# A change to a kernel

A Trainium2 kernel in raw Bass. Each change is traced through the code before it is run; then its result is given, and at the end why.

## The inputs

From the reference program:

~~~python
kernel_name = 'mk_gnn_resnorm_d1_gnn_r32_82b123'
~~~

The reference program's inputs, by name, type and shape:

~~~text
x: float32 [50000, 160]
src: int32 [50000]
dst: int32 [50000]
edge_attr_4: float32 [50000, 4]
edge_attr_8: float32 [50000, 8]
node_vec1: float32 [50000, 1]
L0_gnn_sc_w0: float32 [64, 64]
L0_gnn_sc_w1: float32 [32, 32]
L0_gnn_lin1_w0: float32 [64, 64]
L0_gnn_lin1_w1: float32 [32, 32]
L0_gnn_fc_w1: float32 [8, 64]
L0_gnn_fc_w2: float32 [64, 192]
L0_gnn_lin2_w0: float32 [96, 64]
L0_gnn_lin2_w1: float32 [96, 32]
L0_gnn_lin3_w: float32 [96, 1]
~~~

## The kernel

This version passes the check below. Parts that the changes do not touch are left out, as marked.

~~~python
import concourse.bass as bass
from concourse import mybir
from contextlib import ExitStack
import math
import numpy as np
P = 128
NS, NV, MU = 64, 96, 32
ROW = NS + NV
ROWA = ROW + 1
NW = 2 * NS + 2 * MU
OUTW = ROWA + MU
G = 4
SPARE = 8
EPS = 1e-5
NEIGHBORS = 16.0
UNROLL = 4
class Step:
    def __init__(self, i, c):
        self.i, self.c = i, c
        self.n = c if i is None else i * UNROLL + c
    def __add__(self, d):
        return Step(self.i, self.c + d)
    def slot(self, slots=2):
        return self.c % slots
    def round(self, slots=2):
        return self.c // slots if self.i is None else self.i * (UNROLL // slots) + self.c // slots
    def within(self, count):
        return self.i is not None or 0 <= self.c < count
def wait(eng, sem, count):
    if not isinstance(count, int) or count > 0:
        eng.wait_ge(sem, count)
def software_pipeline(eng, first, last, fill, drain, step):
    count = max(drain - fill + 1, 0) // UNROLL
    for k in range(first, fill):
        step(Step(None, k))
    if count:
        with eng.Fori(0, count, 1) as i:
            for u in range(UNROLL):
                step(Step(i, fill + u))
    for k in range(fill + UNROLL * count, last + 1):
        step(Step(None, k))
def gnn_program(nc, xa, src, dst, dst_rows, ea4, ea8t, fc_w1, fc_w2, lin1_s, lin1_v, lin2_a, lin2_b,
                sc_s, sc_v, ident, later, acc, out):
    fp32, i32 = mybir.dt.float32, mybir.dt.int32
    ALU, ACT = mybir.AluOpType, mybir.ActivationFunctionType
    NT = dst.shape[1]
    NPAIR = NT // 2
    NG = NT // G
    NODES = NT * P
# ... lines 50 to 52 left out
    with ExitStack() as ctx:
        def sb(name, shape, dt=fp32):
            return ctx.enter_context(nc.sbuf_tensor(name, shape, dt))
        def ps(name):
            return ctx.enter_context(nc.psum_tensor(name, [P, 512], fp32))
        def sem(name):
            return ctx.enter_context(nc.semaphore(name))
        ident_sb = sb("ident_sb", [P, P])
        later_sb = sb("later_sb", [P, 2 * P])
        fc_w1_sb = sb("fc_w1_sb", [8, NS])
        fc_w2_sb = sb("fc_w2_sb", [P, NW])
        lin1_s_sb = sb("lin1_s_sb", [P, NS])
        lin1_v_sb = sb("lin1_v_sb", [NV, NV])
        lin2_a_sb = sb("lin2_a_sb", [P, NS + 1 + MU])
        lin2_b_sb = sb("lin2_b_sb", [P, OUTW])
        sc_s_sb = sb("sc_s_sb", [P, NS])
        sc_v_sb = sb("sc_v_sb", [NV, NV])
        half_pi = sb("half_pi", [P, 1])
        minus_half = sb("minus_half", [P, G])
        dst_i = sb("dst_i", [P, NT], i32)
        dst_f = sb("dst_f", [P, NT])
        spare_row = sb("spare_row", [P, NT], i32)
        to_spare = sb("to_spare", [P, NT])
        ea4_sb = sb("ea4_sb", [P, NT, 4])
        zeros = sb("zeros", [P, SPARE * ROWA])
        src_sb = sb("src_sb", [P, UNROLL, 2], i32)
        x_sb = sb("x_sb", [P, UNROLL, 2, ROWA])
# ... lines 80 to 90 left out
        vq_sb = sb("vq_sb", [P, 2, MU, 3])
        feat_sb = sb("feat_sb", [P, UNROLL, 2, OUTW])
        same_sb = sb("same_sb", [P, 2, 3, P])
        junk_sb = sb("junk_sb", [P, 3, P])
        later_cnt = sb("later_cnt", [P, 2, 2])
        shift_sb = sb("shift_sb", [P, 2, 2])
        row_sb = sb("row_sb", [P, UNROLL, 2], i32)
        comb_sb = sb("comb_sb", [P, UNROLL, 2, ROWA])
        xn_sb = sb("xn_sb", [P, UNROLL, G, ROWA])
        cs_sb = sb("cs_sb", [P, UNROLL, G, ROWA])
        xnt_sb = sb("xnt_sb", [P, 2, 2, 4 * P])
        y_sb = sb("y_sb", [P, UNROLL, G, ROW])
        ang = sb("ang", [P, 2, G])
        turns = sb("turns", [P, 2, G])
        red = sb("red", [P, 2, G])
        redabs = sb("redabs", [P, 2, G])
        trig = sb("trig", [P, 2, 2, G])
# ... lines 108 to 111 left out
        rstd = sb("rstd", [P, UNROLL, G])
        minus_mean = sb("minus_mean", [P, G])
        shift = sb("shift", [P, UNROLL, G])
        XT, Z, F, PT, OUT, COMB = (ps(n) for n in ("XT", "Z", "F", "PT", "OUT", "COMB"))
        W = ctx.enter_context(nc.psum_tensor("W", [P, 2, 512], fp32))
        xnt_banks = ((XT, PT), (F, Z))
        sc_banks = ((W[:, 0, :], W[:, 1, :]), (OUT, COMB))
        consts = sem("consts")
        idx_in = sem("idx_in")
        zeroed_tile = sem("zeroed_tile")
        acc_zeroed = sem("acc_zeroed")
        prep = sem("prep")
        weights_scaled = sem("weights_scaled")
        gathered = [sem(f"gathered{s}") for s in range(UNROLL)]
        src_in = [sem(f"src_in{s}") for s in range(UNROLL)]
        e8_in = [sem(f"e8_in{s}") for s in range(UNROLL)]
        dstrow_in = [sem(f"dstrow_in{s}") for s in range(UNROLL)]
        scattered = [sem(f"scattered{j}") for j in range(2)]
        xt_ready, z_ready, f_ready, w_ready = sem("xt_ready"), sem("z_ready"), sem("f_ready"), sem("w_ready")
        prodt_ready, out_ready, comb_ready = sem("prodt_ready"), sem("out_ready"), sem("comb_ready")
        h_done, xt_copied, f_copied, pt_copied = sem("h_done"), sem("xt_copied"), sem("f_copied"), sem("pt_copied")
        out_copied, comb_copied = sem("out_copied"), sem("comb_copied")
        q_done, prod_done, feat_done = sem("q_done"), sem("prod_done"), sem("feat_done")
        same_done, row_done = sem("same_done"), sem("row_done")
        tm_done, ts_done, vq_done, cnt_done, spare_done = (sem(n) for n in ("tm_done", "ts_done", "vq_done", "cnt_done", "spare_done"))
        xn_in = [sem(f"xn_in{s}") for s in range(UNROLL)]
        acc_in = [sem(f"acc_in{s}") for s in range(UNROLL)]
        stored = [sem(f"stored{s}") for s in range(UNROLL)]
        xnt_ready, xnt_copied, sc_ready = sem("xnt_ready"), sem("xnt_copied"), sem("sc_ready")
        red_done, abs_done, trig_done = sem("red_done"), sem("abs_done"), sem("trig_done")
        mv_done, eps_done, rstd_done, norm_done = (sem(n) for n in ("mv_done", "eps_done", "rstd_done", "norm_done"))
        pool_passed, dve_passed, sp_passed = sem("pool_passed"), sem("dve_passed"), sem("sp_passed")
        ang_chain = sem("ang_chain")
        y_chain = sem("y_chain")
        stat_chain = sem("stat_chain")
        triga_done = sem("triga_done")
        shift_done = sem("shift_done")
        block = ctx.enter_context(nc.Block())
        N_CONSTS = 10
        @block.sync
        def _(sp):
            for to, frm in ((ident_sb, ident), (later_sb, later), (fc_w1_sb, fc_w1), (fc_w2_sb, fc_w2),
                            (lin1_s_sb, lin1_s), (lin1_v_sb, lin1_v), (lin2_a_sb, lin2_a),
                            (lin2_b_sb, lin2_b), (sc_s_sb, sc_s), (sc_v_sb, sc_v)):
                sp.dma_start(to[:, :], frm).then_inc(consts, 16)
            sp.wait_ge(zeroed_tile, 1)
            reps = acc.shape[0] // (SPARE * P)
            sp.dma_start(acc.rearrange("(p r k) c -> p r (k c)", p=P, k=SPARE),
                         zeros[:, :].rearrange("p (r c) -> p r c", r=1).to_broadcast([P, reps, SPARE * ROWA])
                         ).then_inc(acc_zeroed, 16)
            def load(k):
                wait(sp, gathered[k.slot(UNROLL)], k.round(UNROLL) * 32)
                sp.sem_inc(sp_passed, 1)
                sp.dma_start(src_sb[:, k.slot(UNROLL), :], src[k.n, :, :]).then_inc(src_in[k.slot(UNROLL)], 16)
                wait(sp, z_ready, (k + (1 - UNROLL)).n)
                sp.sem_inc(sp_passed, 1)
                sp.dma_start(e8_sb[:, k.slot(UNROLL), :], ea8t[k.n, :, :]).then_inc(e8_in[k.slot(UNROLL)], 16)
                wait(sp, same_done, (k + (1 - UNROLL)).n)
                sp.sem_inc(sp_passed, 1)
                sp.dma_start(dstrow_sb[:, k.slot(UNROLL), :, :],
                             dst_rows[k.n, :, :].rearrange("(o j) e -> o j e", o=1).to_broadcast([P, 2, P])
                             ).then_inc(dstrow_in[k.slot(UNROLL)], 16)
            software_pipeline(sp, 0, NPAIR - 1, UNROLL, NPAIR - 1, load)
            def load_nodes(g, first=False):
                wait(sp, y_chain, (g + (1 - UNROLL)).n * (2 * G))
                sp.sem_inc(sp_passed, 1)
                sp.dma_start(xn_sb[:, g.slot(UNROLL), :, :], xa_g[g.n, :, :]).then_inc(xn_in[g.slot(UNROLL)], 16)
                if first:
                    sp.wait_ge(scattered[0], 16 * NPAIR)
                    sp.wait_ge(scattered[1], 16 * NPAIR)
                sp.dma_start(cs_sb[:, g.slot(UNROLL), :, :], acc_g[g.n, :, :]).then_inc(acc_in[g.slot(UNROLL)], 16)
            load_nodes(Step(None, 0), first=True)
            software_pipeline(sp, 1, NG - 1, UNROLL, NG - 1, load_nodes)
        @block.gpsimd
        def _(pool):
            pool.memset(zeros[:, :], 0.0).then_inc(zeroed_tile, 1)
            pool.memset(half_pi[:, :], math.pi / 2).then_inc(prep, 1)
            pool.memset(minus_half[:, :], -0.5).then_inc(prep, 1)
            pool.iota(spare_row[:, :], pattern=[[0, NPAIR], [P, 2]], base=NODES, channel_multiplier=1).then_inc(prep, 1)
            def step(k):
                s = k + -4
                if s.within(NPAIR):
                    if s.i is None and s.c == 0:
                        pool.wait_ge(acc_zeroed, 16)
                    pool.wait_ge(comb_copied, (s + 1).n)
                    pool.wait_ge(row_done, (s + 1).n)
                    for j in range(2):
                        wait(pool, scattered[j], s.n * 16)
                    pool.sem_inc(pool_passed, 1)
                    for j in range(2):
                        pool.indirect_dma_start(
                            out=acc, out_offset=bass.IndirectOffsetOnAxis(ap=row_sb[:, s.slot(UNROLL), j:j + 1], axis=0),
                            in_=comb_sb[:, s.slot(UNROLL), j, :], in_offset=None, compute_op=ALU.add,
                        ).then_inc(scattered[j], 16)
                g = k + 3
                if g.within(NPAIR):
                    wait(pool, xt_ready, (g + (1 - UNROLL)).n)
                    wait(pool, q_done, (g + (1 - UNROLL)).n)
                    wait(pool, src_in[g.slot(UNROLL)], (g.round(UNROLL) + 1) * 16)
                    pool.sem_inc(pool_passed, 1)
                    for j in range(2):
                        pool.indirect_dma_start(
                            out=x_sb[:, g.slot(UNROLL), j, :], out_offset=None, in_=xa,
                            in_offset=bass.IndirectOffsetOnAxis(ap=src_sb[:, g.slot(UNROLL), j:j + 1], axis=0),
                        ).then_inc(gathered[g.slot(UNROLL)], 16)
            software_pipeline(pool, -3, NPAIR + 3, 4, NPAIR - 4, step)
            def node_step(k):
                pool.wait_ge(mv_done, (k + 1).n)
                wait(pool, shift_done, k.n)
                wait(pool, norm_done, (k + (1 - UNROLL)).n)
                pool.sem_inc(pool_passed, 1)
                s = k.slot(UNROLL)
                pool.tensor_scalar(vareps[:, :], meanvar[:, s, :, 1], EPS, None, ALU.add).then_inc(eps_done, 1)
                pool.tensor_scalar(minus_mean[:, :], meanvar[:, s, :, 0], -1.0, None, ALU.mult)
                pool.wait_ge(eps_done, (k + 1).n)
                pool.tensor_tensor(out=rstd[:, s, :], in0=vareps[:, :], in1=minus_half[:, :],
                                   op=ALU.pow).then_inc(rstd_done, 1)
                pool.wait_ge(rstd_done, (k + 1).n)
                pool.tensor_tensor(out=shift[:, s, :], in0=minus_mean[:, :], in1=rstd[:, s, :],
                                   op=ALU.mult).then_inc(shift_done, 1)
            software_pipeline(pool, 0, NG - 1, UNROLL, NG - 1, node_step)
        @block.tensor
        def _(pe):
            pe.wait_ge(consts, 16 * N_CONSTS)
            pe.wait_ge(weights_scaled, 1)
            def step(k):
                e = k + -4
                if e.within(NPAIR):
                    pe.wait_ge(feat_done, (e + 1).n)
                    pe.wait_ge(same_done, (e + 1).n)
                    wait(pe, comb_copied, e.n)
                    for j, b, f, start in ((0, 0, 0, True), (1, 1, 0, True), (1, 2, 1, False)):
                        last = nc.tensor.matmul(COMB[:, j * ROWA:(j + 1) * ROWA], same_sb[:, e.slot(), b, :],
                                                feat_sb[:, e.slot(UNROLL), f, 0:ROWA], start=start, stop=j == 0 or not start)
                    last.then_inc(comb_ready, 1)
                d = k + -2
                if d.within(NPAIR):
                    pe.wait_ge(pt_copied, (d + 1).n)
                    wait(pe, out_copied, d.n)
                    for j in range(2):
                        o = j * OUTW
                        nc.tensor.matmul(OUT[:, o:o + OUTW], pt_sb[:, d.slot(), (2 + j) * P:(3 + j) * P],
                                         lin2_b_sb[:, :], start=True, stop=False)
                        last = nc.tensor.matmul(OUT[:, o + NV:o + OUTW], pt_sb[:, d.slot(), j * P:(j + 1) * P],
                                                lin2_a_sb[:, :], start=False, stop=True)
                    last.then_inc(out_ready, 1)
                c = k + -1
                if c.within(NPAIR):
                    pe.wait_ge(prod_done, (c + 1).n)
                    wait(pe, pt_copied, c.n)
                    for j in range(2):
                        nc.tensor.transpose(PT[:, j * P:(j + 1) * P], pa_sb[:, c.slot(), j, :], ident_sb[:, :])
                    for j in range(2):
                        last = nc.tensor.transpose(PT[:, (2 + j) * P:(3 + j) * P], pb_sb[:, c.slot(), j, :], ident_sb[:, :])
                    last.then_inc(prodt_ready, 1)
                if k.within(NPAIR):
                    pe.wait_ge(xt_copied, (k + 1).n)
                    wait(pe, f_copied, k.n)
                    for j in range(2):
                        nc.tensor.matmul(F[:, j * ROW:j * ROW + NS], xt_sb[NS:P, k.slot(), (2 + j) * P:(3 + j) * P],
                                         lin1_s_sb[NS:P, :], start=True, stop=True)
                        last = nc.tensor.matmul(F[:, j * ROW + NS:(j + 1) * ROW],
                                                xt_sb[0:NV, k.slot(), j * P:(j + 1) * P],
                                                lin1_v_sb[:, :], start=True, stop=True)
                    last.then_inc(f_ready, 1)
                    pe.wait_ge(h_done, (k + 1).n)
                    wait(pe, prod_done, k.n)
                    for j in range(2):
                        last = nc.tensor.matmul(W[:, j, 0:NW], h_sb[j * NS:(j + 1) * NS, k.slot(), :],
                                                fc_w2_sb[j * NS:(j + 1) * NS, :], start=True, stop=True)
                    last.then_inc(w_ready, 1)
                a = k + 1
                if a.within(NPAIR):
                    wait(pe, e8_in[a.slot(UNROLL)], (a.round(UNROLL) + 1) * 16)
                    wait(pe, h_done, a.n)
                    for j in range(2):
                        last = nc.tensor.matmul(Z[j * NS:(j + 1) * NS, 0:P], fc_w1_sb[:, :],
                                                e8_sb[:, a.slot(UNROLL), j * P:(j + 1) * P], start=True, stop=True)
                    last.then_inc(z_ready, 1)
                    wait(pe, gathered[a.slot(UNROLL)], (a.round(UNROLL) + 1) * 32)
                    wait(pe, xt_copied, a.n)
                    for j in range(2):
                        nc.tensor.transpose(XT[:, j * P:(j + 1) * P], x_sb[:, a.slot(UNROLL), j, 0:P], ident_sb[:, :])
                        last = nc.tensor.transpose(XT[:, (2 + j) * P:(3 + j) * P], x_sb[:, a.slot(UNROLL), j, ROW - P:ROW], ident_sb[:, :])
                    last.then_inc(xt_ready, 1)
            software_pipeline(pe, -1, NPAIR + 3, 4, NPAIR - 2, step)
            pe.wait_ge(xt_copied, NPAIR)
            pe.wait_ge(pt_copied, NPAIR)
            pe.wait_ge(prod_done, NPAIR)
            pe.wait_ge(comb_copied, NPAIR)
            def node_step(k):
                if k.within(NG):
                    pe.wait_ge(xnt_copied, (k + 1).n)
                    wait(pe, y_chain, (k + -1).n * (2 * G))
                    for j in range(G):
                        bank = sc_banks[k.slot()][j // 2]
                        o = j % 2 * ROW
                        nc.tensor.matmul(bank[:, o:o + NV], xnt_sb[0:NV, k.slot(), j // 2, (j % 2) * P:(1 + j % 2) * P],
                                         sc_v_sb[:, :], start=True, stop=True)
                        last = nc.tensor.matmul(bank[:, o + NV:o + ROW], xnt_sb[NS:P, k.slot(), j // 2, (2 + j % 2) * P:(3 + j % 2) * P],
                                                sc_s_sb[NS:P, :], start=True, stop=True)
                    last.then_inc(sc_ready, 1)
                a = k + 1
                if a.within(NG):
                    wait(pe, xn_in[a.slot(UNROLL)], (a.round(UNROLL) + 1) * 16)
                    wait(pe, xnt_copied, (a + -1).n)
                    for b in range(2):
                        bank = xnt_banks[a.slot()][b]
                        for j in range(2):
                            nc.tensor.transpose(bank[:, j * P:(j + 1) * P], xn_sb[:, a.slot(UNROLL), 2 * b + j, 0:P], ident_sb[:, :])
                            last = nc.tensor.transpose(bank[:, (2 + j) * P:(3 + j) * P],
                                                       xn_sb[:, a.slot(UNROLL), 2 * b + j, ROW - P:ROW], ident_sb[:, :])
                    last.then_inc(xnt_ready, 1)
            software_pipeline(pe, -1, NG - 1, 1, NG - 2, node_step)
        @block.scalar
        def _(act):
            act.dma_start(dst_i[:, :], dst).then_inc(idx_in, 16)
            act.dma_start(ea4_sb[:, :, :], ea4).then_inc(idx_in, 16)
            def step(k):
                e = k + -4
                if e.within(NPAIR):
                    act.wait_ge(comb_ready, (e + 1).n)
                    for j in range(2):
                        wait(act, scattered[j], (e + (1 - UNROLL)).n * 16)
                    nc.scalar.copy(comb_sb[:, e.slot(UNROLL), :, :], COMB[:, 0:2 * ROWA].rearrange("p (j c) -> p j c", j=2)
                                   ).then_inc(comb_copied, 1)
                d = k + -2
                if d.within(NPAIR):
                    act.wait_ge(out_ready, (d + 1).n)
                    wait(act, comb_ready, (d + (1 - UNROLL)).n)
                    nc.scalar.copy(feat_sb[:, d.slot(UNROLL), :, :], OUT[:, 0:2 * OUTW].rearrange("p (j c) -> p j c", j=2)
                                   ).then_inc(out_copied, 1)
                c = k + -1
                if c.within(NPAIR):
                    act.wait_ge(prodt_ready, (c + 1).n)
                    wait(act, out_ready, (c + -1).n)
                    nc.scalar.copy(pt_sb[:, c.slot(), :], PT[:, :]).then_inc(pt_copied, 1)
                if k.within(NPAIR):
                    act.wait_ge(f_ready, (k + 1).n)
                    wait(act, prod_done, (k + -1).n)
                    nc.scalar.copy(f_sb[:, k.slot(), :, :], F[:, 0:2 * ROW].rearrange("p (j c) -> p j c", j=2)
                                   ).then_inc(f_copied, 1)
                a = k + 1
                if a.within(NPAIR):
                    act.wait_ge(z_ready, (a + 1).n)
                    wait(act, w_ready, (a + -1).n)
                    nc.scalar.activation(h_sb[:, a.slot(), :], Z[:, 0:P], ACT.Silu, scale=1.0 / math.sqrt(8.0)
                                         ).then_inc(h_done, 1)
                    act.wait_ge(xt_ready, (a + 1).n)
                    nc.scalar.copy(xt_sb[:, a.slot(), :], XT[:, :]).then_inc(xt_copied, 1)
            software_pipeline(act, -1, NPAIR + 3, 7, NPAIR - 2, step)
            act.wait_ge(prep, 3)
            def node_step(k):
                a = k + 1
                if a.within(NG):
                    act.wait_ge(red_done, (a + 1).n)
                    wait(act, triga_done, (a + -1).n)
                    nc.scalar.activation(redabs[:, a.slot(), :], red[:, a.slot(), :], ACT.Abs).then_inc(abs_done, 1)
                    nc.scalar.activation(trig[:, a.slot(), 1, :], red[:, a.slot(), :], ACT.Sin)
                    act.wait_ge(abs_done, (a + 1).n)
                    nc.scalar.activation(trig[:, a.slot(), 0, :], redabs[:, a.slot(), :], ACT.Sin,
                                         bias=half_pi[:, :], scale=-1.0).then_inc(trig_done, 1)
                    act.wait_ge(xnt_ready, (a + 1).n)
                    wait(act, sc_ready, (a + -1).n)
                    for b in range(2):
                        last = nc.scalar.copy(xnt_sb[:, a.slot(), b, :], xnt_banks[a.slot()][b][:, :])
                    last.then_inc(xnt_copied, 1)
                s = k + -2
                if s.within(NG):
                    act.wait_ge(shift_done, (s + 1).n)
                    t = s.slot(UNROLL)
                    for j in range(G):
                        last = nc.scalar.activation(y_sb[:, t, j, :], y_sb[:, t, j, :], ACT.Identity,
                                                    bias=shift[:, t, j:j + 1], scale=rstd[:, t, j:j + 1])
                    last.then_inc(norm_done, 1)
                    act.wait_ge(norm_done, (s + 1).n)
                    act.dma_start(out_g[s.n, :, :], y_sb[:, t, :, :]).then_inc(stored[t], 16)
            software_pipeline(act, -1, NG + 1, 2, NG - 2, node_step)
            for s in range(UNROLL):
                act.wait_ge(stored[s], 16 * len(range(s, NG, UNROLL)))
        @block.vector
        def _(dve):
            dve.wait_ge(consts, 16 * N_CONSTS)
            s64, s32 = 1.0 / math.sqrt(NS), 1.0 / math.sqrt(MU)
            s96 = 1.0 / math.sqrt(NS + MU) / math.sqrt(NEIGHBORS)
            for w, s in ((fc_w2_sb, s64), (lin1_s_sb, s64), (lin1_v_sb, s32), (sc_s_sb, s64), (sc_v_sb, s32),
                         (lin2_a_sb, s96), (lin2_b_sb, s96)):
                last = nc.vector.tensor_scalar(w[:, :], w[:, :], s, None, ALU.mult)
            last.then_inc(ang_chain, 1)
            dve.wait_ge(ang_chain, 1)
            nc.vector.tensor_scalar(lin2_a_sb[0:NS, NS:NS + 1], lin2_a_sb[0:NS, NS:NS + 1], 0.1, None, ALU.mult)
            nc.vector.tensor_scalar(lin2_b_sb[NV:P, :], lin2_b_sb[NV:P, :], 1.0 / math.sqrt(3.0), None,
# ... lines 404 to 407 left out
            dve.wait_ge(idx_in, 32)
            nc.vector.tensor_copy(dst_f[:, :], dst_i[:, :]).then_inc(ang_chain, 1)
            dve.wait_ge(ang_chain, 3)
            dve.wait_ge(prep, 3)
            nc.vector.tensor_tensor(to_spare[:, :], spare_row[:, :], dst_f[:, :], ALU.subtract).then_inc(ang_chain, 1)
            dve.wait_ge(ang_chain, 4)
            def step(k):
                d = k + -3
                if d.within(NPAIR):
# ... lines 417 to 430 left out
                    nc.vector.tensor_tensor(o[:, :, 0:NV], o[:, :, 0:NV],
                                            vq_sb[:, :, :, :].rearrange("p j c o -> p j (c o)"),
                                            ALU.add).then_inc(feat_done, 1)
                    dve.wait_ge(same_done, (d + 1).n)
                    for j in range(2):
# ... lines 436 to 446 left out
                if k.within(NPAIR):
                    wait(dve, gathered[k.slot(UNROLL)], (k.round(UNROLL) + 1) * 32)
                    nc.vector.tensor_tensor(q_sb[:, k.slot(UNROLL), :, :], ea4_sb[:, bass.ds(k.n * 2, 2), :],
                                            x_sb[:, k.slot(UNROLL), :, ROW:ROWA].to_broadcast([P, 2, 4]),
                                            ALU.mult).then_inc(q_done, 1)
                if d.within(NPAIR):
                    dve.wait_ge(spare_done, (d + 1).n)
                    for j in range(2):
                        wait(dve, scattered[j], (d + (1 - UNROLL)).n * 16)
                    nc.vector.tensor_tensor(row_sb[:, d.slot(UNROLL), :], shift_sb[:, d.slot(), :],
                                            dst_f[:, bass.ds(d.n * 2, 2)], ALU.add).then_inc(row_done, 1)
                if k.within(NPAIR):
                    f, q = f_sb[:, k.slot(), :, :], q_sb[:, k.slot(UNROLL), :, :]
                    w = W[:, :, 0:NW]
                    dve.wait_ge(q_done, (k + 1).n)
                    dve.wait_ge(f_copied, (k + 1).n)
                    nc.vector.tensor_tensor(tm_sb[:, :, :, :], f[:, :, NS:ROW].rearrange("p j (d c) -> p j d c", d=3),
# ... lines 464 to 471 left out
                    nc.vector.tensor_reduce(ts_sb[:, :, :], tm_sb[:, :, :, :].rearrange("p j d c -> p j c d"),
                                            mybir.AxisListType.X, ALU.add).then_inc(ts_done, 1)
                    for j in range(2):
                        nc.vector.scalar_tensor_tensor(
# ... lines 476 to 485 left out
            MAGIC = 1.5 * 2.0 ** 23
            PI = 3.1415925
            LINKS = 6
            def angle(a):
# ... lines 490 to 495 left out
                dve.wait_ge(ang_chain, at + 1)
                nc.vector.tensor_scalar(tu, an, 1.0 / (2.0 * math.pi), MAGIC, ALU.mult, ALU.add).then_inc(ang_chain, 1)
                yield
                dve.wait_ge(ang_chain, at + 2)
                nc.vector.tensor_scalar(tu, tu, MAGIC, None, ALU.subtract).then_inc(ang_chain, 1)
                yield
                for n, c in enumerate((C1, C2, C3)):
                    dve.wait_ge(ang_chain, at + 3 + n)
                    nc.vector.scalar_tensor_tensor(an, tu, -c, an, ALU.mult, ALU.add).then_inc(ang_chain, 1)
                    yield
                dve.wait_ge(ang_chain, at + 6)
                wait(dve, trig_done, (a + -1).n)
                nc.vector.tensor_scalar(red[:, a.slot(), :], an, -PI, PI, ALU.max, ALU.min).then_inc(red_done, 1)
                yield
            def node_step(k):
                a = k + 2
                links = angle(a) if a.within(NG) else iter(())
                if k.within(NG):
                    t = k.slot(UNROLL)
                    ta = trig_a[:, k.slot(), :, :]
                    dve.wait_ge(triga_done, (k + 1).n)
                    dve.wait_ge(sc_ready, (k + 1).n)
                    wait(dve, stored[t], k.round(UNROLL) * 16)
                    for j in range(G):
                        o = j % 2 * ROW
                        nc.vector.scalar_tensor_tensor(y_sb[:, t, j, :], sc_banks[k.slot()][j // 2][:, o:o + ROW],
                                                       ta[:, 0, j:j + 1], xn_sb[:, t, j, 0:ROW],
                                                       ALU.mult, ALU.add).then_inc(y_chain, 1)
                        next(links, None)
                    for j in range(G):
                        dve.wait_ge(y_chain, k.n * 2 * G + (j + 1))
                        nc.vector.scalar_tensor_tensor(y_sb[:, t, j, :], cs_sb[:, t, j, 0:ROW],
                                                       ta[:, 1, j:j + 1], y_sb[:, t, j, :],
                                                       ALU.mult, ALU.add).then_inc(y_chain, 1)
                        next(links, None)
                    for j in range(G):
                        dve.wait_ge(y_chain, k.n * 2 * G + G + (j + 1))
                        nc.vector.bn_stats(stats[:, j, :], y_sb[:, t, j, :]).then_inc(stat_chain, 1)
                    for j in range(G):
                        dve.wait_ge(stat_chain, k.n * G + (j + 1))
                        dve.sem_inc(dve_passed, 1)
                        last = nc.vector.bn_aggr(meanvar[:, t, j, :], stats[:, j, :])
                    last.then_inc(mv_done, 1)
                for _ in links:
                    pass
                b = k + 1
                if b.within(NG):
                    dve.wait_ge(trig_done, (b + 1).n)
                    attr = xn_sb[:, b.slot(UNROLL), :, ROW:ROWA].rearrange("p g o -> p o g")
                    nc.vector.tensor_tensor(trig_a[:, b.slot(), :, :], trig[:, b.slot(), :, :],
                                            attr.to_broadcast([P, 2, G]), ALU.mult).then_inc(triga_done, 1)
            software_pipeline(dve, -2, NG - 1, UNROLL, NG - 3, node_step)
def layouts(x, src, dst, edge_attr_4, edge_attr_8, node_vec1, sc_w0, sc_w1, lin1_w0, lin1_w1, fc_w1,
# ... lines 549 to 552 left out
    xa = np.zeros((rows, ROWA), f32)
# ... lines 554 to 558 left out
    ea4 = np.zeros((rows, 4), f32)
    ea4[:e] = edge_attr_4
    ea8 = np.zeros((rows, 8), f32)
    ea8[:e] = edge_attr_8
    def by_component(w, rows_grouped, cols_grouped):
        u, c = w.shape
        m = np.zeros((u, 3, c, 3), f32)
        for d in range(3):
            m[:, d, :, d] = w
        if rows_grouped:
            m = m.transpose(1, 0, 2, 3).reshape(3 * u, c, 3)
        else:
            m = m.reshape(3 * u, c, 3)
        if cols_grouped:
            m = m.transpose(0, 2, 1)
        return np.ascontiguousarray(m.reshape(3 * u, 3 * c))
    lin2_a = np.zeros((P, NS + 1 + MU), f32)
    lin2_a[:NS, :NS] = lin2_w0[:NS]
    lin2_a[:NS, NS] = lin3_w[:NS, 0]
    lin2_a[NS:, NS + 1:] = lin2_w1[:NS]
    lin2_b = np.zeros((P, OUTW), f32)
    lin2_b[:NV, :NV] = by_component(lin2_w1[NS:], True, False)
    lin2_b[NV:, NV:ROW] = lin2_w0[NS:]
    lin2_b[NV:, ROW] = lin3_w[NS:, 0]
    order = np.arange(P)
    return {
        "xa": xa,
        "src": np.ascontiguousarray(src_p.reshape(P, tiles // 2, 2).transpose(1, 0, 2)),
        "dst": dst_p.reshape(P, tiles),
        "dst_rows": np.ascontiguousarray(dst_p.reshape(P, tiles).T).reshape(tiles // 2, 2, P),
        "ea4": ea4.reshape(P, tiles, 4),
        "ea8t": np.ascontiguousarray(ea8.reshape(P, tiles // 2, 2, 8).transpose(1, 3, 2, 0)).reshape(tiles // 2, 8, 2 * P),
        "fc_w1": np.asarray(fc_w1),
        "fc_w2": np.concatenate([fc_w2, fc_w2]),
        "lin1_s": np.concatenate([lin1_w0, lin1_w0]),
        "lin1_v": by_component(lin1_w1, False, True),
        "lin2_a": lin2_a,
        "lin2_b": lin2_b,
        "sc_s": np.concatenate([sc_w0, sc_w0]),
        "sc_v": by_component(sc_w1, False, False),
        "ident": np.eye(P, dtype=f32),
        "later": (np.arange(2 * P)[None, :] > order[:, None]).astype(f32),
    }
def kernel(x, src, dst, edge_attr_4, edge_attr_8, node_vec1, L0_gnn_sc_w0, L0_gnn_sc_w1, L0_gnn_lin1_w0,
           L0_gnn_lin1_w1, L0_gnn_fc_w1, L0_gnn_fc_w2, L0_gnn_lin2_w0, L0_gnn_lin2_w1, L0_gnn_lin3_w):
    import concourse.bacc as bacc
    from concourse.bass_utils import run_bass_kernel_spmd
    n = x.shape[0]
    tiles = -(-max(n + 1, src.shape[0]) // (P * 2 * G)) * 2 * G
# ... lines 608 to 611 left out
    args = {k: nc.dram_tensor(k, a.shape, mybir.dt.from_np(a.dtype), kind="ExternalInput").ap()
            for k, a in arrays.items()}
    args["acc"] = nc.dram_tensor("acc", [(tiles + SPARE) * P, ROWA], mybir.dt.float32, kind="Internal").ap()
    args["out"] = nc.dram_tensor("out", [tiles * P, ROW], mybir.dt.float32, kind="ExternalOutput").ap()
# ... lines 616 to 620 left out
~~~

## The check

Each version is built for the chip and then run in the instruction-level simulator with its race detector on. The run must end, and the outputs must be finite and agree with the reference within bounds. A version can fail by a data race, a semaphore race, a deadlock, NaN or inf, wrong values, a read of memory that it has not written, or a refusal by the build. The simulator fills memory that was never written with NaN and refuses most reads of bytes that still belong to an earlier tile.

## Change 1, to the kernel above

~~~diff
--- before.py
+++ after.py
@@ -11,6 +11,9 @@
 OUTW = ROWA + MU
 G = 4
 SPARE = 8
+RING = 20
+AHEAD = 20
+CATCH_UP = 3
 EPS = 1e-5
 NEIGHBORS = 16.0
 UNROLL = 4
@@ -26,6 +29,13 @@
         return self.c // slots if self.i is None else self.i * (UNROLL // slots) + self.c // slots
     def within(self, count):
         return self.i is not None or 0 <= self.c < count
+class Gather(Step):
+    def __init__(self, i, each, c):
+        self.i, self.each, self.c, self.n = i, each, c, i * each + c
+    def __add__(self, d):
+        return Gather(self.i, self.each, self.c + d)
+    def round(self, slots=2):
+        return self.i * (self.each // slots) + self.c // slots
 def wait(eng, sem, count):
     if not isinstance(count, int) or count > 0:
         eng.wait_ge(sem, count)
@@ -39,8 +49,8 @@
                 step(Step(i, fill + u))
     for k in range(fill + UNROLL * count, last + 1):
         step(Step(None, k))
-def gnn_program(nc, xa, src, dst, dst_rows, ea4, ea8t, fc_w1, fc_w2, lin1_s, lin1_v, lin2_a, lin2_b,
-                sc_s, sc_v, ident, later, acc, out):
+def gnn_program(nc, xa, x_last, src, dst, dst_rows, ea4, ea8t, fc_w1, fc_w2, lin1_s, lin1_v, lin2_a, lin2_b,
+                sc_a, sc_b, ident, later, acc, out):
     fp32, i32 = mybir.dt.float32, mybir.dt.int32
     ALU, ACT = mybir.AluOpType, mybir.ActivationFunctionType
     NT = dst.shape[1]
@@ -65,8 +75,8 @@
         lin1_v_sb = sb("lin1_v_sb", [NV, NV])
         lin2_a_sb = sb("lin2_a_sb", [P, NS + 1 + MU])
         lin2_b_sb = sb("lin2_b_sb", [P, OUTW])
-        sc_s_sb = sb("sc_s_sb", [P, NS])
-        sc_v_sb = sb("sc_v_sb", [NV, NV])
+        sc_a_sb = sb("sc_a_sb", [P, ROW])
+        sc_b_sb = sb("sc_b_sb", [P, NS])
         half_pi = sb("half_pi", [P, 1])
         minus_half = sb("minus_half", [P, G])
         dst_i = sb("dst_i", [P, NT], i32)
@@ -94,11 +104,13 @@
         junk_sb = sb("junk_sb", [P, 3, P])
         later_cnt = sb("later_cnt", [P, 2, 2])
         shift_sb = sb("shift_sb", [P, 2, 2])
-        row_sb = sb("row_sb", [P, UNROLL, 2], i32)
-        comb_sb = sb("comb_sb", [P, UNROLL, 2, ROWA])
+        row_sb = sb("row_sb", [P, RING, 2], i32)
+        comb_sb = sb("comb_sb", [P, RING, 2, ROWA])
         xn_sb = sb("xn_sb", [P, UNROLL, G, ROWA])
         cs_sb = sb("cs_sb", [P, UNROLL, G, ROWA])
-        xnt_sb = sb("xnt_sb", [P, 2, 2, 4 * P])
+        xl_sb = sb("xl_sb", [P, UNROLL, P])
+        xnt_a_sb = sb("xnt_a_sb", [P, 2, G, P])
+        xnt_b_sb = sb("xnt_b_sb", [P, 2, P])
         y_sb = sb("y_sb", [P, UNROLL, G, ROW])
         ang = sb("ang", [P, 2, G])
         turns = sb("turns", [P, 2, G])
@@ -115,7 +127,7 @@
         XT, Z, F, PT, OUT, COMB = (ps(n) for n in ("XT", "Z", "F", "PT", "OUT", "COMB"))
         W = ctx.enter_context(nc.psum_tensor("W", [P, 2, 512], fp32))
         xnt_banks = ((XT, PT), (F, Z))
-        sc_banks = ((W[:, 0, :], W[:, 1, :]), (OUT, COMB))
+        sc_banks = (W[:, 0, :], W[:, 1, :], OUT, COMB)
         consts = sem("consts")
         idx_in = sem("idx_in")
         zeroed_tile = sem("zeroed_tile")
@@ -135,11 +147,13 @@
         same_done, row_done = sem("same_done"), sem("row_done")
         tm_done, ts_done, vq_done, cnt_done, spare_done = (sem(n) for n in ("tm_done", "ts_done", "vq_done", "cnt_done", "spare_done"))
         xn_in = [sem(f"xn_in{s}") for s in range(UNROLL)]
+        xl_in = [sem(f"xl_in{s}") for s in range(UNROLL)]
         acc_in = [sem(f"acc_in{s}") for s in range(UNROLL)]
         stored = [sem(f"stored{s}") for s in range(UNROLL)]
         xnt_ready, xnt_copied, sc_ready = sem("xnt_ready"), sem("xnt_copied"), sem("sc_ready")
         red_done, abs_done, trig_done = sem("red_done"), sem("abs_done"), sem("trig_done")
         mv_done, eps_done, rstd_done, norm_done = (sem(n) for n in ("mv_done", "eps_done", "rstd_done", "norm_done"))
+        comb_free = sem("comb_free")
         pool_passed, dve_passed, sp_passed = sem("pool_passed"), sem("dve_passed"), sem("sp_passed")
         ang_chain = sem("ang_chain")
         y_chain = sem("y_chain")
@@ -152,7 +166,7 @@
         def _(sp):
             for to, frm in ((ident_sb, ident), (later_sb, later), (fc_w1_sb, fc_w1), (fc_w2_sb, fc_w2),
                             (lin1_s_sb, lin1_s), (lin1_v_sb, lin1_v), (lin2_a_sb, lin2_a),
-                            (lin2_b_sb, lin2_b), (sc_s_sb, sc_s), (sc_v_sb, sc_v)):
+                            (lin2_b_sb, lin2_b), (sc_a_sb, sc_a), (sc_b_sb, sc_b)):
                 sp.dma_start(to[:, :], frm).then_inc(consts, 16)
             sp.wait_ge(zeroed_tile, 1)
             reps = acc.shape[0] // (SPARE * P)
@@ -176,6 +190,7 @@
                 wait(sp, y_chain, (g + (1 - UNROLL)).n * (2 * G))
                 sp.sem_inc(sp_passed, 1)
                 sp.dma_start(xn_sb[:, g.slot(UNROLL), :, :], xa_g[g.n, :, :]).then_inc(xn_in[g.slot(UNROLL)], 16)
+                sp.dma_start(xl_sb[:, g.slot(UNROLL), :], x_last[g.n, :, :]).then_inc(xl_in[g.slot(UNROLL)], 16)
                 if first:
                     sp.wait_ge(scattered[0], 16 * NPAIR)
                     sp.wait_ge(scattered[1], 16 * NPAIR)
@@ -188,33 +203,52 @@
             pool.memset(half_pi[:, :], math.pi / 2).then_inc(prep, 1)
             pool.memset(minus_half[:, :], -0.5).then_inc(prep, 1)
             pool.iota(spare_row[:, :], pattern=[[0, NPAIR], [P, 2]], base=NODES, channel_multiplier=1).then_inc(prep, 1)
-            def step(k):
-                s = k + -4
-                if s.within(NPAIR):
-                    if s.i is None and s.c == 0:
-                        pool.wait_ge(acc_zeroed, 16)
-                    pool.wait_ge(comb_copied, (s + 1).n)
-                    pool.wait_ge(row_done, (s + 1).n)
-                    for j in range(2):
-                        wait(pool, scattered[j], s.n * 16)
-                    pool.sem_inc(pool_passed, 1)
-                    for j in range(2):
-                        pool.indirect_dma_start(
-                            out=acc, out_offset=bass.IndirectOffsetOnAxis(ap=row_sb[:, s.slot(UNROLL), j:j + 1], axis=0),
-                            in_=comb_sb[:, s.slot(UNROLL), j, :], in_offset=None, compute_op=ALU.add,
-                        ).then_inc(scattered[j], 16)
-                g = k + 3
-                if g.within(NPAIR):
-                    wait(pool, xt_ready, (g + (1 - UNROLL)).n)
-                    wait(pool, q_done, (g + (1 - UNROLL)).n)
-                    wait(pool, src_in[g.slot(UNROLL)], (g.round(UNROLL) + 1) * 16)
-                    pool.sem_inc(pool_passed, 1)
-                    for j in range(2):
-                        pool.indirect_dma_start(
-                            out=x_sb[:, g.slot(UNROLL), j, :], out_offset=None, in_=xa,
-                            in_offset=bass.IndirectOffsetOnAxis(ap=src_sb[:, g.slot(UNROLL), j:j + 1], axis=0),
-                        ).then_inc(gathered[g.slot(UNROLL)], 16)
-            software_pipeline(pool, -3, NPAIR + 3, 4, NPAIR - 4, step)
+            pool.sem_inc(comb_free, RING)
+            def gather(g):
+                wait(pool, xt_ready, (g + (1 - UNROLL)).n)
+                wait(pool, q_done, (g + (1 - UNROLL)).n)
+                wait(pool, src_in[g.slot(UNROLL)], (g.round(UNROLL) + 1) * 16)
+                pool.sem_inc(pool_passed, 1)
+                for j in range(2):
+                    pool.indirect_dma_start(
+                        out=x_sb[:, g.slot(UNROLL), j, :], out_offset=None, in_=xa,
+                        in_offset=bass.IndirectOffsetOnAxis(ap=src_sb[:, g.slot(UNROLL), j:j + 1], axis=0),
+                    ).then_inc(gathered[g.slot(UNROLL)], 16)
+            def scatter(n, slot):
+                pool.wait_ge(row_done, n + 1)
+                pool.wait_ge(comb_copied, n + 1)
+                for j in range(2):
+                    wait(pool, scattered[j], n * 16)
+                if not isinstance(n, int) or n > 0:
+                    pool.sem_inc(comb_free, 1)
+                for j in range(2):
+                    pool.indirect_dma_start(
+                        out=acc, out_offset=bass.IndirectOffsetOnAxis(ap=row_sb[:, slot, j:j + 1], axis=0),
+                        in_=comb_sb[:, slot, j, :], in_offset=None, compute_op=ALU.add,
+                    ).then_inc(scattered[j], 16)
+            ahead = min(AHEAD, NPAIR)
+            software_pipeline(pool, 0, ahead - 1, UNROLL, ahead - 1, gather)
+            pool.wait_ge(acc_zeroed, 16)
+            scatter(0, 0)
+            def bodies(g0, s0, gathers, count):
+                if count > 0:
+                    with pool.Fori(0, count, 1) as i:
+                        for u in range(RING):
+                            if u * gathers // RING < (u + 1) * gathers // RING:
+                                g = u * gathers // RING
+                                gather(Gather(i, gathers, g0 + g))
+                            scatter(i * RING + (s0 + u), (s0 + u) % RING)
+            fewer = RING - UNROLL
+            catch_up = min(CATCH_UP, (NPAIR - ahead) // fewer)
+            bodies(ahead, 1, fewer, catch_up)
+            g0, s0 = ahead + catch_up * fewer, 1 + catch_up * RING
+            even = (NPAIR - g0) // RING
+            bodies(g0, s0, RING, even)
+            for g in range(g0 + even * RING, NPAIR):
+                gather(Step(None, g))
+                scatter(g - g0 + s0, (g - g0 + s0) % RING)
+            for n in range(s0 + NPAIR - g0, NPAIR):
+                scatter(n, n % RING)
             def node_step(k):
                 pool.wait_ge(mv_done, (k + 1).n)
                 wait(pool, shift_done, k.n)
@@ -300,28 +334,29 @@
             pe.wait_ge(prod_done, NPAIR)
             pe.wait_ge(comb_copied, NPAIR)
             def node_step(k):
-                if k.within(NG):
-                    pe.wait_ge(xnt_copied, (k + 1).n)
-                    wait(pe, y_chain, (k + -1).n * (2 * G))
-                    for j in range(G):
-                        bank = sc_banks[k.slot()][j // 2]
-                        o = j % 2 * ROW
-                        nc.tensor.matmul(bank[:, o:o + NV], xnt_sb[0:NV, k.slot(), j // 2, (j % 2) * P:(1 + j % 2) * P],
-                                         sc_v_sb[:, :], start=True, stop=True)
-                        last = nc.tensor.matmul(bank[:, o + NV:o + ROW], xnt_sb[NS:P, k.slot(), j // 2, (2 + j % 2) * P:(3 + j % 2) * P],
-                                                sc_s_sb[NS:P, :], start=True, stop=True)
-                    last.then_inc(sc_ready, 1)
                 a = k + 1
                 if a.within(NG):
                     wait(pe, xn_in[a.slot(UNROLL)], (a.round(UNROLL) + 1) * 16)
                     wait(pe, xnt_copied, (a + -1).n)
-                    for b in range(2):
-                        bank = xnt_banks[a.slot()][b]
-                        for j in range(2):
-                            nc.tensor.transpose(bank[:, j * P:(j + 1) * P], xn_sb[:, a.slot(UNROLL), 2 * b + j, 0:P], ident_sb[:, :])
-                            last = nc.tensor.transpose(bank[:, (2 + j) * P:(3 + j) * P],
-                                                       xn_sb[:, a.slot(UNROLL), 2 * b + j, ROW - P:ROW], ident_sb[:, :])
+                    wait(pe, xl_in[a.slot(UNROLL)], (a.round(UNROLL) + 1) * 16)
+                    bank_a, bank_b = xnt_banks[a.slot()]
+                    nc.tensor.transpose(bank_b[:, 0:P], xl_sb[:, a.slot(UNROLL), :], ident_sb[:, :])
+                    for j in range(G):
+                        last = nc.tensor.transpose(bank_a[:, j * P:(j + 1) * P], xn_sb[:, a.slot(UNROLL), j, 0:P], ident_sb[:, :])
                     last.then_inc(xnt_ready, 1)
+                if k.within(NG):
+                    pe.wait_ge(xnt_copied, (k + 1).n)
+                    for j in range(G):
+                        if k.i is not None or k.c > 0:
+                            pe.wait_ge(y_chain, (k + -1).n * (2 * G) + (j + 1))
+                        nc.tensor.matmul(sc_banks[j][:, 0:ROW], xnt_a_sb[:, k.slot(), j, :],
+                                         sc_a_sb[:, :], start=True, stop=False)
+                    for j in range(G):
+                        r = j * (ROW - P)
+                        last = nc.tensor.matmul(sc_banks[j][:, NV:ROW], xnt_b_sb[r:r + ROW - P, k.slot(), :],
+                                                sc_b_sb[r:r + ROW - P, :], start=False, stop=True,
+                                                )
+                    last.then_inc(sc_ready, 1)
             software_pipeline(pe, -1, NG - 1, 1, NG - 2, node_step)
         @block.scalar
         def _(act):
@@ -331,9 +366,8 @@
                 e = k + -4
                 if e.within(NPAIR):
                     act.wait_ge(comb_ready, (e + 1).n)
-                    for j in range(2):
-                        wait(act, scattered[j], (e + (1 - UNROLL)).n * 16)
-                    nc.scalar.copy(comb_sb[:, e.slot(UNROLL), :, :], COMB[:, 0:2 * ROWA].rearrange("p (j c) -> p j c", j=2)
+                    act.wait_ge(comb_free, (e + 1).n)
+                    nc.scalar.copy(comb_sb[:, e.n % RING, :, :], COMB[:, 0:2 * ROWA].rearrange("p (j c) -> p j c", j=2)
                                    ).then_inc(comb_copied, 1)
                 d = k + -2
                 if d.within(NPAIR):
@@ -373,9 +407,9 @@
                                          bias=half_pi[:, :], scale=-1.0).then_inc(trig_done, 1)
                     act.wait_ge(xnt_ready, (a + 1).n)
                     wait(act, sc_ready, (a + -1).n)
-                    for b in range(2):
-                        last = nc.scalar.copy(xnt_sb[:, a.slot(), b, :], xnt_banks[a.slot()][b][:, :])
-                    last.then_inc(xnt_copied, 1)
+                    bank_a, bank_b = xnt_banks[a.slot()]
+                    nc.scalar.copy(xnt_a_sb[:, a.slot(), :, :].rearrange("p j e -> p (j e)"), bank_a[:, :])
+                    nc.scalar.copy(xnt_b_sb[:, a.slot(), :], bank_b[:, 0:P]).then_inc(xnt_copied, 1)
                 s = k + -2
                 if s.within(NG):
                     act.wait_ge(shift_done, (s + 1).n)
@@ -394,7 +428,7 @@
             dve.wait_ge(consts, 16 * N_CONSTS)
             s64, s32 = 1.0 / math.sqrt(NS), 1.0 / math.sqrt(MU)
             s96 = 1.0 / math.sqrt(NS + MU) / math.sqrt(NEIGHBORS)
-            for w, s in ((fc_w2_sb, s64), (lin1_s_sb, s64), (lin1_v_sb, s32), (sc_s_sb, s64), (sc_v_sb, s32),
+            for w, s in ((fc_w2_sb, s64), (lin1_s_sb, s64), (lin1_v_sb, s32), (sc_a_sb[0:NV, :], s32), (sc_a_sb[NV:P, :], s64), (sc_b_sb, s64),
                          (lin2_a_sb, s96), (lin2_b_sb, s96)):
                 last = nc.vector.tensor_scalar(w[:, :], w[:, :], s, None, ALU.mult)
             last.then_inc(ang_chain, 1)
@@ -451,9 +485,8 @@
                                             ALU.mult).then_inc(q_done, 1)
                 if d.within(NPAIR):
                     dve.wait_ge(spare_done, (d + 1).n)
-                    for j in range(2):
-                        wait(dve, scattered[j], (d + (1 - UNROLL)).n * 16)
-                    nc.vector.tensor_tensor(row_sb[:, d.slot(UNROLL), :], shift_sb[:, d.slot(), :],
+                    dve.wait_ge(comb_free, (d + 1).n)
+                    nc.vector.tensor_tensor(row_sb[:, d.n % RING, :], shift_sb[:, d.slot(), :],
                                             dst_f[:, bass.ds(d.n * 2, 2)], ALU.add).then_inc(row_done, 1)
                 if k.within(NPAIR):
                     f, q = f_sb[:, k.slot(), :, :], q_sb[:, k.slot(UNROLL), :, :]
@@ -517,8 +550,7 @@
                     dve.wait_ge(sc_ready, (k + 1).n)
                     wait(dve, stored[t], k.round(UNROLL) * 16)
                     for j in range(G):
-                        o = j % 2 * ROW
-                        nc.vector.scalar_tensor_tensor(y_sb[:, t, j, :], sc_banks[k.slot()][j // 2][:, o:o + ROW],
+                        nc.vector.scalar_tensor_tensor(y_sb[:, t, j, :], sc_banks[j][:, 0:ROW],
                                                        ta[:, 0, j:j + 1], xn_sb[:, t, j, 0:ROW],
                                                        ALU.mult, ALU.add).then_inc(y_chain, 1)
                         next(links, None)
@@ -580,9 +612,13 @@
     lin2_b[:NV, :NV] = by_component(lin2_w1[NS:], True, False)
     lin2_b[NV:, NV:ROW] = lin2_w0[NS:]
     lin2_b[NV:, ROW] = lin3_w[NS:, 0]
+    sc_a = np.zeros((P, ROW), f32)
+    sc_a[:NV, :NV] = by_component(sc_w1, False, False)
+    sc_a[NV:, NV:] = sc_w0[:P - NV]
     order = np.arange(P)
     return {
         "xa": xa,
+        "x_last": np.ascontiguousarray(xa[:, P:ROW].reshape(tiles // G, P, G * (ROW - P))),
         "src": np.ascontiguousarray(src_p.reshape(P, tiles // 2, 2).transpose(1, 0, 2)),
         "dst": dst_p.reshape(P, tiles),
         "dst_rows": np.ascontiguousarray(dst_p.reshape(P, tiles).T).reshape(tiles // 2, 2, P),
@@ -594,8 +630,8 @@
         "lin1_v": by_component(lin1_w1, False, True),
         "lin2_a": lin2_a,
         "lin2_b": lin2_b,
-        "sc_s": np.concatenate([sc_w0, sc_w0]),
-        "sc_v": by_component(sc_w1, False, False),
+        "sc_a": sc_a,
+        "sc_b": np.concatenate([sc_w0[P - NV:]] * G),
         "ident": np.eye(P, dtype=f32),
         "later": (np.arange(2 * P)[None, :] > order[:, None]).astype(f32),
     }
~~~

### Trace

1. Hunks in order.
 - Constants RING=20, AHEAD=20, CATCH_UP=3, and class `Gather`.
 - Arguments x_last, sc_a, sc_b. Tiles sc_a_sb [128,160] and sc_b_sb [128,64].
 - row_sb and comb_sb get 20 slots. New xl_sb, xnt_a_sb, xnt_b_sb.
 - `sc_banks` becomes four banks: W0, W1, OUT, COMB. Semaphores xl_in and comb_free.
 - SP loads constants and xl_sb.
 - Pool gets separate `gather`, `scatter` and `bodies`.
 - PE node step is reordered, with a K=128 and a K=32 matmul per j.
 - ACT and DVE wait on comb_free, and the ring index is `n % RING`.
 - ACT copies two tiles. DVE scales the weights and reads `sc_banks[j][:, 0:ROW]`.
 - Host layouts for x_last, sc_a, sc_b.

2. Do the Pool loops cover each pair once? With a large NPAIR, gathers 0..19 come first, then `scatter(0, 0)`. A catch-up body has 16 gathers and 20 scatters. At u=0, 0 < 0 is false, so scatter 1 runs. At u=1, 0 < 1 gives gather 20, then scatter 2. At u=19, 15 < 16 gives gather 35, then scatter 20. Three trips end at gather 67 and scatter 60, so g0=68 and s0=61. The next bodies pair gather 68 with scatter 61. The tail uses g-g0+s0, and the last loop starts at s0+NPAIR-g0. With NPAIR below 20, ahead=NPAIR and the last loop starts at 1. Every index appears once.

3. Slots in `Gather`: each is 16 or 20, both multiples of 4. Thus `c % 4` equals n % 4, and `i * (each // 4) + c // 4` equals n//4. Gather 36 (i=1, c=20) has slot 0 and round 9, so it waits src_in[0] >= 160. Correct. The scatter slot (s0+u)%20 equals n%20, since each trip adds 20.

4. Can the ring deadlock? Scatter n needs comb_copied n+1. The PE combine of n is at the head of step n+4, after step n+3 took gathered pair n+4. So gathers through n+4 must be issued. The smallest lead is before scatter 61, with gathers through 68 issued against 65 needed. In the other direction, gather 19 needs xt_ready 16 and q_done 16. DVE step 15 is preceded by row writes up to about 12, and comb_free is already 20. Later, gather g needs rows only up to about g-7, while free slots reach 19 plus the scatters issued. No cycle appears.

5. Is a ring slot free when overwritten? ACT waits `comb_free >= e+1`. For e=20 this is 21, so one increment beyond the initial 20. That increment is in scatter 1, after `scattered[j] >= 16`, so scatter 0 has landed. For e=47 the value 48 is reached in scatter 28, after scattered >= 448, so scatters 0..27 are complete. The same value frees the row_sb slot. Each scattered semaphore has one DMA in flight, so its full count means landed data. All comb_free increments come from Pool's sequencer in order, so no semaphore race follows. The removed scattered waits on ACT and DVE are covered.

6. Accumulating DMAs: scatter n still waits both semaphores at 16n before reading acc for the add. The two DMAs of one scatter run together, as in the unchanged arrangement of rows. The first scatter follows `acc_zeroed`. The warning about an accumulate beside another write is observed across pairs.

7. Node loads: xl_sb of group g is rewritten after y_chain >= 8(g-3). For g=4 that is 8, so the `y_chain` steps of group 0 are finished in DVE, which had waited sc_ready 1, after the PE transpose of xl_sb slot 0. Closed. xl_in has one semaphore per slot.

8. PE node order: k=-1 transposes group 0 into XT, PT. k=0 transposes group 1 into F, Z, then multiplies group 0. Group 2 waits xnt_copied 1 before reusing XT, PT. ACT's copy of group 2 waits sc_ready 1 before reusing slot 0. PE matmul 1 waits xnt_copied 2, which ACT reaches without matmul 1. The chain advances.

9. Four shared output banks: at k=1, bank j waits y_chain >= j+1, and DVE's j-th first-loop read raises exactly that value. At k=5 the bound is 32+j+1. Each j is a separate 2 KiB bank. At k=0 OUT and COMB are used. comb_copied NPAIR depends on feat_done NPAIR, hence OUT was copied. prod_done guards W. No bank conflict is left.

10. Accumulation: the first matmul has start=True over columns 0:160, setting their bits. The second, start=False, adds columns 96:160 of the same bank. The groups lie in different banks, so no start clears another partial sum. Row sets for the second are 0, 32, 64, 96, one bank each. The four small matmuls may overlap but never share a bank. Between the full matmul on bank j and its small one stand three others.

11. Values: transposed xa columns 0..127 meet sc_a, where rows 96..127 hold sc_w0[:32] in columns 96..159. xl gives columns 128..159 for node j at rows 32j..32j+31, against sc_b rows holding sc_w0[32:64]. Scales are s32 for rows 0..95 and s64 for rows 96..127 and for sc_b. x_last uses row g*512+4p+j. The xa_g view and the body filling xa lie in left-out lines, so the match cannot be confirmed there.

12. Operand legality: xnt_a copies 512 floats, one bank. The K=32 matmul takes both operands at partition r, and at j=3 r=96. Passing code starts PE operands only at 0 and 64. The Trainium skill (TensorE page) allows a row tile at 0/32/64/96 if the tile position agrees with the start. Here no position is given, and the call ends with a bare `)` after `stop=True,`, where an argument would sit. So j=3 rests on the builder deriving a row position of 96 itself. The Trainium skill does not say that it does. This suspicion stays open.

13. Space: comb_sb grows from 5152 to 25760 bytes and the other changes are small, so about 20 KiB in all. The total cannot be formed here, since some tiles lie in left-out lines.

14. Weighing: synchronisation, ring indices, PSUM reuse and weights close on printed lines. The exposed place is the K=32 matmul at partition 96 with no stated tile position, met at build time ahead of any run. If the builder does not place it, refusal comes first; if it does, the version should pass, with ring overwrite closed by `act.wait_ge(comb_free, (e + 1).n)`. A refusal is slightly the more likely forecast.

Verdict before the run: the build refuses it (chance of passing: 42 in 100).

### Result

The version passed the check.

## Why change 1 passed

A near version deadlocked:

~~~text
DeadlockException: Deadlock detected!
simulate(): machine quiescent with 6 timeline(s) still parked — deadlock:
  Core 0: ACT waits for PE, PE waits for PL, PL waits for ACT.
  The program has branches, so an instruction said to be still to come may never run.
  Core 0: ACT is stuck at I-2690 (TensorCopy, kernel.py:395): xt_ready (Sem124) is 80 and must be >= 81. PE I-2042 (Matmult, kernel.py:329) adds 1 on each pass of its loop, and PE is stuck in that loop at I-2164; 6 more instructions would add to it.
[cut]
~~~

From that version to this one:

~~~diff
--- before.py
+++ after.py
@@ -14,5 +14,5 @@
 RING = 20
 AHEAD = 20
-CATCH_UP = 4
+CATCH_UP = 3
 EPS = 1e-5
 NEIGHBORS = 16.0
~~~

The delicate place is Pool's interleave of gathers and scatters. In the code, `scatter(n)` waits `comb_copied` n+1. PE combines pair n at the head of step n+4, and the end of step n+3 needs pair n+4 gathered. Pool must therefore have issued gathers through n+4 before it blocks in scatter n.

A catch-up body issues 16 gathers for 20 scatters, so each trip costs four pairs of lead. `CATCH_UP = 3` stops this in time. In the third trip scatter 56 has gathers through 63 against 60 needed, and scatter 60 has 67 against 64. The following bodies issue 20 of each and hold a lead of 7.

With `CATCH_UP = 4`, the fourth trip issues gather 79 at u=14. At u=15, `15 * 16 // 20` and `16 * 16 // 20` are both 12, so no gather comes before scatter 76, which needs pair 80. PE then waits for that gather, ACT waits for PE's transpose, and Pool waits for ACT's copy. The message shows this cycle, with `xt_ready` at 80 and 81 needed. That Pool is parked in scatter 76 is derived from the code, since the message does not print Pool's instruction.

On a chip. No chip run of this version is shown, and a pass in the simulator leaves that open.

The trace in hindsight. Step 12 went wrong. It took `xnt_b_sb[r:r + ROW - P, k.slot(), :]` at r=96 as a likely build refusal because the call names no tile position, and read meaning into a bare `)`. It assumed that the builder might not derive a position. The kernel's own `xt_sb[NS:P, ...]` matmuls start at partition 64 without one, and the TensorE page lists 96 among the legal starts, with the row position following from the operands' start. That evidence favoured legality; the run shows that the build accepts it.

Step 4 had the right rule and correct figures at scatter 61, but looked at the trip boundary only and did not show how narrow the count of trips is. Its "row writes up to about 12" is slightly off: before q of pair 15, the last row written is pair 11, the twelfth, needing `comb_free` 12. Its "about g-7" is off by the same one pair: the last row needed is that of pair g-8. Step 14 let the doubt in step 12 outweigh a closed synchronisation argument.

To carry over. When one in-order queue interleaves producers and consumers at unequal rates, compute the smallest lead inside every trip, at the positions that skip a producer too, and compare it with the pipeline depth that the consumer's wait implies.
